# A change to a kernel

A Trainium2 kernel in raw Bass. Each change is traced through the code before it is run; then its result is given, and at the end why.

## The inputs

From the reference program:

~~~python
kernel_name = 'mk_flamingo_gated_d2_seqx_r8_3fe86b'
~~~

The reference program's inputs, by name, type and shape:

~~~text
x: float32 [16, 128, 256]
ctx_2048: float32 [16, 128, 256]
itok_BxS_0_1023: int32 [16, 128]
g_xattn: float32 [2]
g_ffn: float32 [2]
L0_xattn_ssm_kernel: float32 [16, 256]
L0_xattn_D: float32 [16]
L0_ffn_Wr: float32 [16, 256]
L0_ffn_bias: float32 [16]
L0_ffn_Wg: float32 [16, 256, 128]
L0_ffn_Wu: float32 [16, 256, 128]
L0_ffn_Wd: float32 [16, 128, 256]
L0_ffn_sWg: float32 [256, 128]
L0_ffn_sWu: float32 [256, 128]
L0_ffn_sWd: float32 [128, 256]
L1_xattn_W_kvc: float32 [256, 64]
L1_xattn_W_dq: float32 [256, 96]
L1_xattn_W_uq: float32 [96, 2048]
L1_xattn_W_qr: float32 [96, 1024]
L1_xattn_W_uk: float32 [64, 2048]
L1_xattn_W_kr: float32 [64, 64]
L1_xattn_W_uv: float32 [64, 2048]
L1_xattn_W_o: float32 [2048, 256]
L1_ffn_w1: float32 [682, 256]
L1_ffn_w3: float32 [682, 256]
L1_ffn_w2: float32 [256, 682]
~~~

## The kernel

This version passes the check below. Parts that the changes do not touch are left out, as marked.

~~~python
import concourse.bass as bass
from concourse import mybir
from contextlib import ExitStack
B, S, D = 16, 128, 256
NT = 16
DK = D // 128
E, I = 16, 128
NH0, HD0 = 16, 8
NB = 47
H, HD, KVC, QC, R = 16, 128, 64, 96, 64
HID = 682
NC = (HID + 127) // 128
LAST = HID - (NC - 1) * 128
NPAIR = HD0 * (HD0 + 1) // 2
PA = 21
PB = NPAIR - PA
LN_EPS = 1e-5
W_EPS = 1e-9
NEG = -1e30
LOOKBACK = 8
FFN_ROWS = (26, 27)
FFN_ABS = 8
FFN_SCALE = 11
TERNARY = (13, 14, 15, 20, 21, 22)
DVE_SUM = 256
EARLY = 10
GU_BANKS, Y_BANKS = (2, 5), (3, 4)
UP_BANKS = ((0, 1), (3, 4))
DOWN_BANKS = ((2, 5), (0, 1), (3, 4), (6, 7))
HALVES = 10
SUMS_DVE = (0, 1)
PARTNER = [(i + 16) % 32 for i in range(32)]
SCALE = 1.0 / (HD + R) ** 0.5
C_ID, C_COS, C_SIN, C_K4 = 0, 128, 256, 384
C_TRI, C_THR, C_IOTA, C_BLK, C_UP = 512, 768, 784, 800, 800 + NB
C_J = C_UP + 128
C_B = C_J + HD0
C_TOK = C_B + B
NCF = C_TOK + NT
def flamingo_kernel(nc, x, ctxd, segT, gates, ssm, ssmD, WrT, rbias, Wg, Wu, Wd, sWg, sWu, sWd,
                    Wkvc, Wdq, WuqT, Wqr, WukT, Wkr, WuvT, Wo, w1T, w3T, w2T, constf, out):
    f32, bf16, i32, u32 = mybir.dt.float32, mybir.dt.bfloat16, mybir.dt.int32, mybir.dt.uint32
    ALU = mybir.AluOpType
    ACT = mybir.ActivationFunctionType
    AX = mybir.AxisListType.X
    def diag(d):
        return (d * HD0 - d * (d - 1) // 2) * B
    ctx = ExitStack()
    with ctx:
        def sb(name, shape, dt=f32):
            return ctx.enter_context(nc.sbuf_tensor(name, shape, dt))
        def sem(name):
            return ctx.enter_context(nc.semaphore(name))
        cf = sb("cf", [128, NCF])
        cb = sb("cb", [128, 384], bf16)
        ident, cosT, sinT = cf[:, C_ID:C_ID + 128], cf[:, C_COS:C_COS + 128], cf[:, C_SIN:C_SIN + 128]
        identb, trib, placeb = cb[:, 0:128], cb[:, 128:256], cb[:, 256:384]
        onesb = sb("onesb", [128, 128], bf16)
        onesf = sb("onesf", [128, 128])
        X = sb("X", [128, NT, D])
        XN = sb("XN", [128, NT, D])
        CT = sb("CT", [128, DK, NT, 128])
        QT = sb("QT", [128, DK, NT, 128])
        WE = sb("WE", [128, (DK * E * 2 * I) + E * D])
        WGU = WE[:, 0:DK * E * 2 * I].rearrange("p (k e c) -> p k e c", k=DK, e=E)
        WD = WE[:, DK * E * 2 * I:].rearrange("p (e d) -> p e d", e=E)
# ... lines 67 to 70 left out
        gt = sb("gt", [128, 4])
        tg = sb("tg", [128, 4])
        WN = sb("WN", [QC, H // 2, 2, KVC])
        WRA, WRS = (WE[0:QC, lo:lo + 1024].rearrange("p (m a c) -> p m a c", m=H // 2, a=2) for lo in (9216, 10240))
        R2 = sb("R2", [128, 1536])
        CW = sb("CW", [128, H // 2, D])
# ... lines 77 to 90 left out
        small = sb("small", [128, 64])
# ... lines 92 to 99 left out
        AR = sb("AR", [128, 15872])
        def ar(lo, n):
            return AR[:, lo:lo + n]
        T = ar(0, 4096).rearrange("p (h l) -> p h l", h=NH0)
        kv = ar(8192, 2 * DK * NPAIR * B).rearrange("p (u k n) -> p u k n", u=2, k=DK)
# ... lines 105 to 110 left out
        RT = ar(6144, 2048)
        SG = 8192
# ... lines 113 to 134 left out
        Q = WE[:, 0:2048].rearrange("p (u h n) -> p u h n", u=2, h=2)
        P = WE[:, 2048:4096].rearrange("p (u i k) -> p u i k", u=2, i=8)
        PT = WE[:, 4096:6144].rearrange("p (u i k) -> p u i k", u=2, i=8)
# ... lines 138 to 141 left out
        OT = [v.rearrange("p (m b q) -> p m b q", m=H // 2, b=4) for v in (CTf, QTf)]
# ... lines 143 to 166 left out
        PSt = ctx.enter_context(nc.psum_tensor("PS", [128, 8, 512], f32))
        def bank(k, n=1):
            return PSt[:, k, :] if n == 1 else PSt[:, k:k + n, :]
        Xn = nc.dram_tensor("Xn", [NT * 128, D], f32, kind="Internal").ap()
        YG = nc.dram_tensor("YG", [NB * 128, D], f32, kind="Internal").ap()
        Z = nc.dram_tensor("Z", [NH0, 384], f32, kind="Internal").ap()
        Xm = nc.dram_tensor("Xm", [B, S, D], f32, kind="Internal").ap()
# ... lines 174 to 190 left out
        s.ident_in = sem("ident_in")
        s.zk_d = sem("zk_d")
        s.zk_out = sem("zk_out")
        s.const = sem("const")
# ... lines 195 to 214 left out
        s.small = sem("small")
        s.rstd1 = sem("rstd1")
        s.xn1 = sem("xn1")
        s.x_xp = sem("x_xp")
        s.x_T = sem("x_T")
        s.tg_ready = sem("tg_ready")
# ... lines 221 to 224 left out
        s.res1 = sem("res1")
# ... lines 226 to 265 left out
        s.kv_first = sem("kv_first")
# ... lines 267 to 270 left out
        s.prod_ready = sem("prod_ready")
# ... lines 272 to 308 left out
        s.ln1_stats = sem("ln1_stats")
# ... lines 310 to 322 left out
        ctx_in = [s.ctx0, s.ctx1, s.ctx2, s.ctx3]
        x_in = [s.x0, s.x1, s.x2, s.x3]
        yg_out = [s.yg0, s.yg1, s.yg2, s.yg3]
        def rope_sums(u, a):
            on_dve = u in SUMS_DVE
            earlier = [v for v in range(u) if (v in SUMS_DVE) == on_dve]
            count = sum(1 if v < HALVES else 2 for v in earlier)
            return (s.q_rd if on_dve else s.q_r), count + (1 if u < HALVES else a + 1)
        block = ctx.enter_context(nc.Block())
        @block.sync
        def _(sp):
            def rows_in(c):
                sp.dma_start(X[:, 4 * c:4 * c + 4, :], x[:, 4 * c:4 * c + 4, :]).then_inc(x_in[c], 16)
            def context_in(c):
                sp.dma_start(CT[:, :, 4 * c:4 * c + 4, :], ctxd[:, :, 4 * c:4 * c + 4, :]).then_inc(ctx_in[c], 16)
            def toeplitz_in(c):
                src = bass.AP(Z.tensor, 384 * 4 * c, [[1, 128], [384, 4], [1, 256]])
                sp.dma_start(T[:, 4 * c:4 * c + 4, :], src).then_inc(toep[c], 16)
# ... lines 341 to 343 left out
            rows_in(0)
            sp.dma_start(ident, constf[:, C_ID:C_ID + 128]).then_inc(s.ident_in, 16)
            sp.wait_ge(s.zk_d, 1)
            sp.dma_start(Z, zk[:, :]).then_inc(s.zk_out, 16)
# ... lines 348 to 354 left out
            context_in(2)
            sp.dma_start(cf[:, C_ID + 128:], constf[:, C_ID + 128:]).then_inc(s.const, 16)
            toeplitz_in(2)
            context_in(3)
# ... lines 359 to 375 left out
            for t in range(NT):
                if t < NT - 1:
                    sp.wait_ge(s.xn2, t + 1)
                else:
                    sp.wait_ge(s.xn2_last, 1)
                sp.dma_start(Xn[t * 128:(t + 1) * 128, :], XN[:, t, :]).then_inc(s.xn_out, 16)
            sp.wait_ge(s.out_ready, NT)
            for dst, src in ((uqT, WuqT), (ukT, WukT), (uvT, WuvT), (wo, Wo)):
                sp.dma_start(dst, src.rearrange("(h p) c -> p h c", p=128)).then_inc(s.ab_w, 16)
            for m in range(NB):
# ... lines 386 to 394 left out
                if m == 20:
                    sp.wait_ge(s.xm_out, 4 * HD0 * 16)
                if m >= 20 and m % 3 == 2 and (m - 20) // 3 < 8:
                    c = (m - 20) // 3
# ... lines 399 to 414 left out
        def _(act):
            act.dma_start(CT[:, :, 0:4, :], ctxd[:, :, 0:4, :]).then_inc(ctx_in[0], 16)
            act.dma_start(gt[:, :], gates.unsqueeze(0).to_broadcast([128, 4])).then_inc(s.small, 16)
            def normalise(t, signal):
                nc.scalar.activation(XN[:, t, :], X[:, t, :], ACT.Identity, bias=shift[:, t:t + 1],
                                     scale=rstd[:, t:t + 1]).then_inc(signal, 1)
            def squares(h):
                act.wait_ge(ctx_in[h // 4], 16)
                if h >= 2:
                    act.wait_ge(s.y_ready, h - 1)
                nc.scalar.activation(kv[:, h % 2, :, 0:HD0 * B], CT[:, :, h, :], ACT.Square).then_inc(s.kv_sq, 1)
            squares(0)
            squares(1)
            for c in range(5):
                if c < 4:
                    act.wait_ge(s.rstd1, 4 * c + 4)
                    for t in range(4 * c, 4 * c + 4):
                        normalise(t, s.xn1)
                if c >= 1:
                    for u in (2 * c - 2, 2 * c - 1):
                        act.wait_ge(s.x_xp, u + 1)
                        nc.scalar.activation(QT[:, :, 2 * u:2 * u + 2, :].rearrange("p k t n -> p t k n"),
                                             bank(6 + u % 2).rearrange("p (t k n) -> p t k n", t=2, k=DK), ACT.Copy).then_inc(s.x_T, 1)
                        if u == 1 or u == 4:
                            squares((2, 3)[u // 4])
            act.wait_ge(s.small, 16)
            nc.scalar.activation(tg[:, :], gt[:, :], ACT.Tanh).then_inc(s.tg_ready, 1)
            def shared_parts(g):
                act.wait_ge(s.sh_up, g + 1)
                nc.scalar.activation(shs[:, g, :], bank(UP_BANKS[g % 2][0]), ACT.Silu)
                if g >= 2:
                    act.wait_ge(s.sh_h, g - 1)
                nc.scalar.activation(shu[:, g % 2, :], bank(UP_BANKS[g % 2][1]), ACT.Copy).then_inc(s.sh_copied, 1)
            for t in range(NT):
                if t + 4 < NT:
                    squares(t + 4)
                if t < NT - 2:
                    act.wait_ge(s.rstd2, t + 1)
                    normalise(t, s.xn2)
                if t == NT - 3:
                    act.wait_ge(s.rstd2, t + 2)
                    normalise(t + 1, s.xn2)
                if 2 <= t < NT - 2:
                    act.wait_ge(s.res1, t + 3)
                    nc.scalar.activation(QT[:, :, t - 2, :], bank(6 + t % 2)[:, 256:512].rearrange("p (k n) -> p k n", k=DK),
                                         ACT.Copy).then_inc(s.xn2_T, 1)
            act.wait_ge(s.xn2_xp, 1)
            nc.scalar.activation(QT[:, :, 12:14, :], bank(5).rearrange("p (t k n) -> p k t n", t=2, k=DK), ACT.Copy).then_inc(s.xn2_T, 1)
            for i in range(2):
                act.wait_ge(s.xn2_xp, 2 + i)
                nc.scalar.activation(QT[:, :, 14 + i, :], bank(6 + i)[:, 0:256].rearrange("p (k n) -> p k n", k=DK), ACT.Copy).then_inc(s.xn2_T, 1)
            shared_parts(0)
            act.wait_ge(s.max_sub, 1)
            L = RT[:, 0:256]
# ... lines 469 to 472 left out
            for n in range(NB + 2):
                if n < NB:
# ... lines 475 to 477 left out
                    nc.scalar.activation(xgT[:, n % 2, :, :], bank(n % 2)[:, 0:256].rearrange("p (k t) -> p k t", k=DK),
                                         ACT.Copy).then_inc(s.xg_T, 1)
                m = n - 1
                if 0 <= m < NB:
# ... lines 482 to 486 left out
                if m >= 0:
                    act.wait_ge(s.y_blk, m + 1)
                    if m >= 4:
                        act.wait_ge(yg_out[m % 4], 16 * (m // 4))
                    nc.scalar.activation(yb[:, m % 4, :], bank(Y_BANKS[m % 2])[:, 0:D], ACT.Copy).then_inc(s.y_sb, 1)
            def latent(g, c):
                if c < 2:
                    act.wait_ge(s.xn3_xp, 2 * g + c + 1)
                    nc.scalar.activation(xbT[:, :, c * 256:(c + 1) * 256], bank(4 if g else 4 + c).rearrange("p (k n) -> p k n", k=DK),
                                         ACT.Copy).then_inc(s.xn3_T, 1)
                    if g == 0:
                        act.wait_ge(s.qc_ready if c else s.qc_first, 1)
                        nc.scalar.activation(qc[0][:, 256 * c:256 * c + 256], bank(2 + c)[0:QC, 0:256],
                                             ACT.Copy).then_inc(s.qc_sb if c else s.qc_left, 1)
                else:
                    act.wait_ge(s.qc_ready, g + 1)
                    nc.scalar.activation(qc[g % 2], bank(4)[0:QC, :], ACT.Copy).then_inc(s.qc_sb, 1)
            def q_nope(u):
                act.wait_ge(s.proj_n, u + 1)
                if u >= 2:
                    act.wait_ge(s.s_ready, 2 * u - 2)
                if u < HALVES:
                    nc.scalar.activation(Q[:, u % 2, 0, :], bank(2), ACT.Copy).then_inc(s.q_n, 1)
                    return
                nc.scalar.activation(Q[0:64, u % 2, 0, :], bank(2)[0:64, :], ACT.Copy)
                nc.scalar.activation(Q[64:128, u % 2, 1, :], bank(2)[64:128, :], ACT.Copy).then_inc(s.q_n, 1)
            act.wait_ge(s.ab_w, 8 * 16)
            nc.scalar.activation(Wkrs[:, :], Wkrs[:, :], ACT.Copy, scale=SCALE).then_inc(s.kr_w, 1)
            act.wait_ge(s.slots, 1)
            nc.scalar.activation(expsum[:, :], second[:, :], ACT.Exp)
            for c in range(4):
                act.wait_ge(s.kc_ready, c + 1)
                nc.scalar.activation(K01[0:64, :, 32 * c:32 * c + 32].rearrange("p b s -> p s b"),
                                     bank(c % 2)[0:64, :].rearrange("p (s b) -> p s b", b=B), ACT.Copy).then_inc(s.kc_sb, 1)
            for c in range(2):
                if c:
                    act.wait_ge(s.kr_ready, 2)
                    nc.scalar.activation(kr1, bank(1), ACT.Copy).then_inc(s.kr1_sb, 1)
                act.wait_ge(s.ab_ready, c + 1)
                nc.scalar.activation(WN[:, 4 * c:4 * c + 4, :, :], bank(4 + c)[0:QC, :].rearrange("p (m a c) -> p m a c", a=2, c=KVC),
                                     ACT.Copy, scale=SCALE).then_inc(s.ab_sb, 1)
            for c in range(4):
                act.wait_ge(s.cw_ready, c + 1)
                nc.scalar.activation(CW[:, 2 * c:2 * c + 2, :], bank(6 + c % 2).rearrange("p (m d) -> p m d", m=2),
                                     ACT.Copy).then_inc(s.cw_sb, 1)
            latent(0, 0)
            for c in range(2):
                act.wait_ge(s.kt_ready, c + 1)
                nc.scalar.activation(KVr[:, 8 * c:8 * c + 8, :], bank(6 + c).rearrange("p (b c) -> p b c", b=8), ACT.Copy).then_inc(s.kt_sb, 1)
            def split_rows(g, t):
                act.wait_ge(s.xn4_xp, 2 * g + t + 1)
                if g >= 2:
                    act.wait_ge(s.up_ready, NC * (g - 1))
                nc.scalar.activation(xp[g % 2][0][:, :, t * 256:(t + 1) * 256],
                                     bank(t if g else 4).rearrange("p (k n) -> p k n", k=DK), ACT.Copy).then_inc(s.split_hi, 1)
            latent(0, 1)
            q_nope(0)
            for u in range(34):
# ... lines 545 to 559 left out
                if 1 <= u < 33:
                    act.wait_ge(s.p_xp, u)
                    if u >= 3:
                        act.wait_ge(s.pv_ready, u - 2)
                    nc.scalar.activation(PT[:, (u - 1) % 2], bank(5, 2).rearrange("p a (i q) -> p (a i) q", i=4), ACT.Copy).then_inc(s.pt_sb, 1)
                if u >= 2:
                    act.wait_ge(s.pv_ready, u - 1)
                    if u - 2 >= 16:
                        act.wait_ge(s.op_ready, 8 * ((u - 2) // 8 - 1))
                    nc.scalar.activation(OT[(u - 2) // 8 % 2][:, (u - 2) % 8, :, :], bank(7).rearrange("p (b q) -> p b q", b=4),
                                         ACT.Copy).then_inc(s.ot_ready, 1)
                if g < 3 and m in (2, 4, 5):
                    latent(g + 1, (2, 4, 5).index(m))
                if u in FFN_ROWS:
                    split_rows(0, FFN_ROWS.index(u))
                if FFN_ABS <= u < FFN_ABS + 3:
                    i, w = u - FFN_ABS, (w1f, w3f, w2f)[u - FFN_ABS]
                    act.wait_ge(s.w_ffn, 64)
                    w = w.rearrange("p k n -> p (k n)")
                    nc.scalar.activation(wtmp[:, 0:w.shape[1]], w, ACT.Abs, accum_out=small[:, 32 + i:33 + i]).then_inc(s.abs_sum, 1)
                    act.wait_ge(s.abs_sum, i + 1)
            for n in range(4 * NC):
# ... lines 582 to 586 left out
                nc.scalar.activation(sl[0:m, n % 2, :], bank(2 + 2 * (n % 2))[0:m, :], ACT.Silu,
                                     scale=small[0:m, 40:41]).then_inc(s.up_silu, 1)
                act.wait_ge(s.g_ready, n + 1)
                if g >= 2 and c == 0:
                    act.wait_ge(s.dn_ready, 4 * (g - 1))
                nc.scalar.activation(gs[g % 2][0][0:m, c, :], gg[0:m, n % 2, :], ACT.Copy).then_inc(s.g_hi, 1)
                if c in (1, 2) and g < 3:
                    split_rows(g + 1, c - 1)
        @block.tensor
        def _(pe):
            mm = nc.tensor.matmul
            tr = nc.tensor.transpose
            pe.wait_ge(s.ident_in, 16)
            def transpose_rows(u):
                pe.wait_ge(s.xn1, 2 * u + 2)
                if u >= 2:
                    pe.wait_ge(s.x_T, u - 1)
                for t in range(2):
                    for k in range(DK):
                        ins = tr(bank(6 + u % 2)[:, (2 * t + k) * 128:(2 * t + k + 1) * 128],
                                 XN[:, 2 * u + t, k * 128:(k + 1) * 128], ident)
                ins.then_inc(s.x_xp, 1)
            def conv(h):
                if h == 0:
                    pe.wait_ge(s.kv_first, 1)
                else:
                    pe.wait_ge(s.kv_ready, h)
                pe.wait_ge(s.kv_sq, h + 1)
                if h % 4 == 0:
                    pe.wait_ge(toep[h // 4], 16)
                if h >= 2:
                    pe.wait_ge(s.prod_raw, h - 1)
                p = 3 * (h % 2)
                for lo, dst, n0, n in ((0, bank(p)[:, 0:PA * B], 0, PA * B), (0, bank(p + 2)[:, 0:PB * B], PA * B, PB * B),
                                       (1, bank(p + 1)[:, 0:PA * B], 0, PA * B),
                                       (1, bank(p + 2)[:, PB * B:2 * PB * B], PA * B, PB * B)):
                    for k in range(lo + 1):
                        ins = mm(dst, T[:, h, (lo - k) * 128:(lo - k + 1) * 128], kv[:, h % 2, k, n0:n0 + n],
                                 start=(k == 0), stop=(k == lo))
                ins.then_inc(s.y_ready, 1)
            def token_sum(t):
                pe.wait_ge(s.prod_ready, t + 1)
                if t == 0:
                    pe.wait_ge(s.x_T, NT // 2)
                if t >= 2:
                    pe.wait_ge(s.res1, t - 1)
                if t >= 6:
                    pe.wait_ge(s.xn2_T, t - 5)
                if t >= 4:
                    pe.wait_ge(s.xn2, t - 3)
                    for k in range(DK):
                        tr(bank(6 + t % 2)[:, 256 + k * 128:256 + (k + 1) * 128], XN[:, t - 4, k * 128:(k + 1) * 128], ident)
                for k, slots in enumerate(((0, 1, 2, 3), (0, 1, 2, 3, 6, 7))):
                    for i in slots:
                        ins = mm(bank(6 + t % 2)[:, k * 128:(k + 1) * 128], prod[:, t % 2, k, i * 128:(i + 1) * 128], ident,
                                 start=(i == 0), stop=(i == slots[-1]), is_transpose=True)
                ins.then_inc(s.out_ready, 1)
            def shared_up(g, c):
                if g >= 2:
                    pe.wait_ge(s.sh_copied, g - 1)
                for k in range(DK):
                    ins = mm(bank(UP_BANKS[g % 2][c]), sWgu[:, k, c, :], QT[:, k, 4 * g:4 * g + 4, :].rearrange("p t n -> p (t n)"),
                             start=(k == 0), stop=(k == DK - 1))
                if c:
                    ins.then_inc(s.sh_up, 1)
            def logits(lo, hi):
                for t in range(lo, hi):
                    for k in range(DK):
                        ins = mm(bank(2)[:, t * E:(t + 1) * E], QT[:, k, t, :], Wr[:, k, :], start=(k == 0), stop=(k == DK - 1))
                return ins
            for h in range(NT + 1):
                if h < NT:
                    conv(h)
                else:
                    pe.wait_ge(s.shared_w, 5 * 16)
                    pe.wait_ge(s.xn2_T, EARLY)
                    pe.wait_ge(s.prod_raw, NT - 1)
                    logits(0, EARLY).then_inc(s.lg_ready, 1)
                for u in ((0, 1, 2, 3), (4, 5, 6, 7))[h] if h < 2 else ():
                    transpose_rows(u)
                if h >= 1:
                    token_sum(h - 1)
            def shared_down(g):
                pe.wait_ge(s.sh_h, g + 1)
                for t in range(4):
                    ins = mm(bank(DOWN_BANKS[g][t // 2])[:, (t % 2) * 256:(t % 2 + 1) * 256], shs[:, g, t * 128:(t + 1) * 128], sWdn[:, :],
                             start=True, stop=True)
                ins.then_inc(s.sh_dn, 1)
            def turn_rows(t, b3, lo):
                for k in range(DK):
                    ins = tr(bank(b3)[:, lo + k * 128:lo + (k + 1) * 128], XN[:, t, k * 128:(k + 1) * 128], ident)
                return ins
# ... lines 679 to 682 left out
            pe.wait_ge(s.xn2, 15)
            pe.wait_ge(s.res1, NT - 1)
            turn_rows(14, 6, 0).then_inc(s.xn2_xp, 1)
            pe.wait_ge(s.xn2_T, 12)
            logits(EARLY, 12)
            shared_up(0, 0)
            pe.wait_ge(s.xn2_last, 1)
            pe.wait_ge(s.res1, NT)
            turn_rows(15, 7, 0).then_inc(s.xn2_xp, 1)
            pe.wait_ge(s.xn2_T, 14)
# ... lines 693 to 724 left out
            def spread():
                pe.wait_ge(s.spread, 1)
                pe.wait_ge(s.sh_res, 4)
                for v in range(4):
                    ins = mm(bank(6)[:, v * B:(v + 1) * B], SP4[:, v, :], cf[:, C_B:C_B + B], start=True, stop=True)
                ins.then_inc(s.spread_ps, 1)
# ... lines 731 to 733 left out
            for n in range(NB + 2):
# ... lines 735 to 759 left out
                if 0 <= m < NB:
# ... lines 761 to 763 left out
                    mm(bank(Y_BANKS[m % 2])[:, 0:D], hT[:, m % 2, :], WD[:, bass.ds(experts.pop(m), 1), :].rearrange("p e d -> p (e d)"),
                       start=True, stop=True).then_inc(s.y_blk, 1)
            spread()
            LATENT = (2, 4, 5)
            def latent(g, c):
# ... lines 769 to 772 left out
                if c < 2:
# ... lines 774 to 782 left out
                    if g == 0:
# ... lines 784 to 786 left out
                        for k in range(DK):
                            ins = mm(bank(2 + c)[0:QC, 0:256], Wdqs[:, k, :], xbT[:, k, c * 256:(c + 1) * 256],
                                     start=(k == 0), stop=(k == DK - 1))
                        ins.then_inc(s.qc_ready if c else s.qc_first, 1)
                else:
                    pe.wait_ge(s.xn3_T, 2 * g + 2)
# ... lines 793 to 795 left out
            def project(u):
                g, m = u // 8, u % 8
                if m == 0:
                    pe.wait_ge(s.qc_sb, g + 1)
                if u:
                    pe.wait_ge(s.q_n, u)
                    mm(bank(2), WN[:, m, :, :].rearrange("p a c -> p (a c)"), qc[g % 2], start=True, stop=True).then_inc(s.proj_n, 1)
                    pe.wait_ge(s.rope_read, u)
                mm(bank(3), (WRS if u < HALVES else WRA)[:, m, :, :].rearrange("p a c -> p (a c)"), qc[g % 2], start=True, stop=True).then_inc(s.proj, 1)
                if u == 0:
                    mm(bank(2), WN[:, m, :, :].rearrange("p a c -> p (a c)"), qc[g % 2], start=True, stop=True).then_inc(s.proj_n, 1)
# ... lines 807 to 838 left out
            def transpose_probs(u):
                pe.wait_ge(s.p_norm, u + 1)
                if u >= 1:
                    pe.wait_ge(s.pt_sb, u)
                for i in range(8):
                    ins = tr(bank(5 + i // 4)[:, (i % 4) * 128:(i % 4 + 1) * 128], P[:, u % 2, i, :], ident)
                ins.then_inc(s.p_xp, 1)
            def attend(u):
                g = u // 8
                pe.wait_ge(s.pt_sb, u + 1)
                if u >= 1:
                    pe.wait_ge(s.ot_ready, u)
                for b in range(4):
                    for a in range(2):
                        ins = mm(bank(7)[64 * a:64 * a + 64, b * 128:(b + 1) * 128], KVr[:, 4 * g + b, :], PT[:, u % 2, 4 * a + b, :],
                                 start=True, stop=True)
                ins.then_inc(s.pv_ready, 1)
            def out_piece(i, b3):
                g, b, half = i // 8, i % 8 // 2, i % 2
                pe.wait_ge(s.ot_ready, 8 * (g + 1))
                for m in range(H // 2):
                    ins = mm(bank(b3)[:, 0:128], OT[g % 2][:, m, b, :], CW[:, m, half * 128:(half + 1) * 128],
                             start=(m == 0), stop=(m == H // 2 - 1))
                ins.then_inc(s.op_ready, 1)
            def keys_rope(c):
                for half in range(2):
                    b = 8 * c + 4 * half
                    ins = mm(bank(c)[64 * half:64 * half + 64, :], Wkrs[:, :], K01[0:64, b:b + 4, :].rearrange("p b s -> p (b s)"),
                             start=True, stop=True)
                ins.then_inc(s.kr_ready, 1)
# ... lines 869 to 900 left out
            def keys_transposed():
                pe.wait_ge(s.cw_sb, 4)
                for c in range(2):
                    for i in range(8):
                        ins = tr(bank(6 + c)[:, i * 64:(i + 1) * 64], K01[0:64, 8 * c + i, :], ident[0:64, 0:64])
                    ins.then_inc(s.kt_ready, 1)
            def rows(g, t):
                pe.wait_ge(s.xn4, 4 * g + 2 * t + 2)
                if g >= 2:
                    pe.wait_ge(s.split_lo, 2 * (g - 1) + t + 1)
                for b in range(2):
                    for k in range(DK):
                        ins = tr(bank(t if g else 4)[:, k * 256 + b * 128:k * 256 + (b + 1) * 128], x3n[:, 2 * t + b, k * 128:(k + 1) * 128], ident)
                ins.then_inc(s.xn4_xp, 1)
# ... lines 915 to 932 left out
            def down(g, b):
                pe.wait_ge(s.g_lo, NC * (g + 1))
                if g == 0 and b < 2:
                    pe.wait_ge(s.res3, 31 + b)
                else:
                    pe.wait_ge(s.yout, 4 * g + b - 1)
                for c in range(NC):
                    m = min(128, HID - c * 128)
                    for q, part in enumerate(gs[g % 2]):
                        ins = mm(bank(6 + b % 2)[:, 0:D], part[0:m, c, b * 128:(b + 1) * 128], w2q[0:m, c, :],
                                 start=(c == 0 and q == 0), stop=(c == NC - 1 and q == 1))
                ins.then_inc(s.dn_ready, 1)
# ... lines 945 to 953 left out
            for u in range(34):
# ... lines 955 to 967 left out
                if u >= 10:
                    v = u - 1
                    if v // 8 < 3 and v % 8 in LATENT[0:2]:
                        pe.wait_ge(s.xn3_T, 2 * (v // 8 + 1) + LATENT.index(v % 8) + 1)
                    elif v // 8 < 3 and v % 8 == LATENT[2]:
                        pe.wait_ge(s.qc_sb, v // 8 + 2)
                    elif v == FFN_SCALE:
                        pe.wait_ge(s.scale_sb, 1)
                    elif v in FFN_ROWS:
                        pe.wait_ge(s.split_lo, FFN_ROWS.index(v) + 1)
                    elif v >= 10:
                        pe.wait_ge(s.res3, u - 10)
# ... lines 980 to 991 left out
                if u == FFN_SCALE:
                    pe.wait_ge(s.abs_sum, 3)
                    pe.wait_ge(s.res3, u - 9)
                    mm(bank(4)[:, 0:3], onesf[:, :], small[:, 32:35], start=True, stop=True).then_inc(s.scale_r, 1)
            for n in range(4 * NC):
                g, c = n // NC, n % NC
# ... lines 998 to 1026 left out
        def _(pool):
# ... lines 1028 to 1033 left out
            done = [0]
            def rsqrt(lo, n, wait, value, signal, shifted=False, added=False):
                pool.wait_ge(wait, value)
                if added:
                    tt(rstd[:, lo:lo + n], rstd[:, lo:lo + n], mhalf[:, lo:lo + n], ALU.pow).then_inc(signal, 1)
                    return
                nc.gpsimd.tensor_scalar(rstd[:, lo:lo + n], mv[:, lo:lo + n, 1], LN_EPS, None, ALU.add).then_inc(s.pool, 1)
                done[0] += 1
                pool.wait_ge(s.pool, done[0])
                ins = tt(rstd[:, lo:lo + n], rstd[:, lo:lo + n], mhalf[:, lo:lo + n], ALU.pow)
                if not shifted:
                    ins.then_inc(signal, 1)
                    return
                ins.then_inc(s.pool, 1)
                nc.gpsimd.tensor_scalar(shift[:, lo:lo + n], mv[:, lo:lo + n, 0], -1.0, None, ALU.mult).then_inc(s.pool, 1)
                done[0] += 2
                pool.wait_ge(s.pool, done[0])
                tt(shift[:, lo:lo + n], shift[:, lo:lo + n], rstd[:, lo:lo + n], ALU.mult).then_inc(signal, n)
            def products(h):
                pool.wait_ge(ctx_in[h // 4], 16)
                if h == 2:
                    pool.wait_ge(s.kv_first, 1)
                if h >= 2:
                    pool.wait_ge(s.y_ready, h - 1)
                for d in range(1, HD0):
                    n = (HD0 - d) * B
                    ins = tt(kv[:, h % 2, :, diag(d):diag(d) + n], CT[:, :, h, 0:n], CT[:, :, h, d * B:], ALU.mult)
                ins.then_inc(s.kv_ready, 1)
            rsqrt(0, 4, s.ln1_stats, 1, s.rstd1, True)
            products(1)
            for c in range(1, 4):
                rsqrt(4 * c, 4, s.ln1_stats, c + 1, s.rstd1, True)
            for h in range(NT):
                if h + 2 < NT:
                    products(h + 2)
                if h % 2 and h >= 3:
                    rsqrt(h - 3, 2, s.ln2_stats, h - 1, s.rstd2, True)
            rsqrt(NT - 2, 1, s.ln2_stats, NT - 1, s.rstd2, True)
            rsqrt(NT - 1, 1, s.ln2_stats, NT, s.rstd2)
            def shared_product(g):
                pool.wait_ge(s.sh_copied, g + 1)
                tt(shs[:, g, :], shs[:, g, :], shu[:, g % 2, :], ALU.mult).then_inc(s.sh_h, 1)
            def chained(ins):
                ins.then_inc(s.pool, 1)
                done[0] += 1
                pool.wait_ge(s.pool, done[0])
            shared_product(0)
            pool.wait_ge(s.exp_r, 1)
            pool.wait_ge(s.expsum, 1)
            pool.wait_ge(s.tg_ready, 1)
            chained(nc.gpsimd.tensor_scalar(expsum[:, :], expsum[:, :], W_EPS, 1.0, ALU.mult, ALU.add))
            chained(tt(expsum[:, :], expsum[:, :], second[:, :], ALU.add))
# ... lines 1086 to 1107 left out
            def gather(b):
                if b >= 4:
                    pool.wait_ge(s.res2, b - 3)
                for q in range(2):
                    pool.indirect_dma_start(out=gb[:, b % 4, q, :], out_offset=None, in_=YG,
                                            in_offset=bass.IndirectOffsetOnAxis(ap=slotB[:, q, b:b + 1], axis=0)).then_inc(gat[b % 4], 16)
# ... lines 1114 to 1153 left out
        def _(dve):
# ... lines 1155 to 1159 left out
            def link(ins):
                steps[0] += 1
                ins.then_inc(s.dve, 1)
                dve.wait_ge(s.dve, steps[0])
            def stats(t, wait_last, signal):
                link(nc.vector.bn_stats(st[:, t, :], X[:, t, :]))
                ins = nc.vector.bn_aggr(mv[:, t, :], st[:, t, :])
                if signal is not None:
                    ins.then_inc(signal, 1)
            def normalise(t, dst):
                return ts(dst, X[:, t, :], mv[:, t, 0:1], rstd[:, t:t + 1], ALU.subtract, ALU.mult)
            def both(first, step, n):
                (part, parts), (half, halves) = first.ap[0], first.ap[1]
                return bass.AP(first.tensor, first.offset, [[part, parts], [half, halves], [step, 2], [1, n]])
            nc.vector.memset(zk[:, :], 0.0).then_inc(s.zk_set, 1)
            dve.wait_ge(s.ssm, 32)
            tt(zk[:, 127:128], zk[:, 127:128], dsb[:, :], ALU.add).then_inc(s.zk_d, 1)
            for c in range(4):
                dve.wait_ge(x_in[c], 16)
                for t in range(4 * c, 4 * c + 4):
                    stats(t, None, s.ln1_stats if t == 4 * c + 3 else None)
                if c == 0:
                    dve.wait_ge(ctx_in[0], 16)
                    for d in range(1, HD0):
                        n = (HD0 - d) * B
                        ins = tt(kv[:, 0, :, diag(d):diag(d) + n], CT[:, :, 0, 0:n], CT[:, :, 0, d * B:], ALU.mult)
                    ins.then_inc(s.kv_first, 1)
            dve.wait_ge(s.ident_in, 16)
            dve.wait_ge(s.const, 16)
            link(nc.vector.tensor_copy(identb, ident))
            link(nc.vector.tensor_copy(trib, cf[:, C_UP:C_UP + 128]))
            link(nc.vector.tensor_copy(placeb, cf[:, C_K4:C_K4 + 128]))
            L = RT[:, 0:256].rearrange("p (t e) -> p t e", t=NT)
            top = R2[:, 0:128].rearrange("p (t v) -> p t v", t=NT)
            idx = R2[:, 128:256].bitcast(u32).rearrange("p (t v) -> p t v", t=NT)
            idf = R2[:, 256:288].rearrange("p (v t) -> p v t", v=2)
            oh = RT[:, 256:768].rearrange("p (v t e) -> p v t e", v=2, t=NT)
            def biased(lo, hi):
                return tt(L[:, lo:hi, :], bank(2)[:, lo * E:hi * E].rearrange("p (t e) -> p t e", e=E),
                          rb[:, :].unsqueeze(1).to_broadcast([128, hi - lo, E]), ALU.add)
            def largest(lo, hi):
                for t in range(lo, hi):
                    ins = nc.vector.max(top[:, t, :], L[:, t, :])
                return ins
            def indices(lo, hi):
                for t in range(lo, hi):
                    ins = nc.vector.max_index(idx[:, t, :], top[:, t, :], L[:, t, :])
                return ins
            def onehots(lo, hi):
                link(nc.vector.tensor_copy(idf[:, :, lo:hi].rearrange("p v t -> p t v"), idx[:, lo:hi, 0:2]))
                for v in range(2):
                    ins = tt(oh[:, v, lo:hi, :], idf[:, v, lo:hi].unsqueeze(2).to_broadcast([128, hi - lo, E]),
                             cf[:, C_IOTA:C_IOTA + E].unsqueeze(1).to_broadcast([128, hi - lo, E]), ALU.is_equal)
                return ins
            for h in range(NT + 1):
                if h < NT:
                    dve.wait_ge(s.y_ready, h + 1)
                    if h % 2 == 0:
                        dve.wait_ge(s.x_T, h // 2 + 1)
                    if h >= 2:
                        dve.wait_ge(s.out_ready, h - 1)
                    pr, q = prod[:, h % 2, :, :], QT[:, :, h, :]
                    p = 3 * (h % 2)
                    tt(pr[:, :, 0:HD0 * B], bank(p, 2)[:, :, 0:HD0 * B], q, ALU.mult)
                    for d in range(1, HD0):
                        n = (HD0 - d) * B
                        if d <= 2:
                            y = bank(p, 2)[:, :, diag(d):diag(d) + n]
                        else:
                            o = diag(d) - PA * B
                            y = bank(p + 2)[:, 0:2 * PB * B].rearrange("p (k n) -> p k n", k=2)[:, :, o:o + n]
                        ins = tt(both(pr[:, :, d * 144:d * 144 + n], 1024 - 272 * d, n),
                                 y.unsqueeze(2).to_broadcast([128, DK, 2, n]), both(q[:, :, 0:n], d * B, n), ALU.mult)
                    ins.then_inc(s.prod_raw, 1)
                t = h - 1
                if t == NT - 1:
                    dve.wait_ge(s.lg_ready, 1)
                    dve.wait_ge(s.shared_w, 5 * 16)
                    link(biased(0, EARLY))
                    link(largest(0, EARLY))
                if 0 <= t < NT:
                    if t == 0:
                        dve.wait_ge(s.tg_ready, 1)
                    dve.wait_ge(s.out_ready, t + 1)
                    stt(X[:, t, :], bank(6 + t % 2)[:, 0:256], tg[:, 0:1], X[:, t, :], ALU.mult, ALU.add).then_inc(s.res1, 1)
                if h < NT:
                    dve.wait_ge(s.prod_raw, h + 1)
# ... lines 1247 to 1249 left out
                if 0 <= t < NT:
                    dve.wait_ge(s.res1, t + 1)
                    stats(t, None, s.ln2_stats)
            indices(0, 6)
            dve.wait_ge(s.rstd2, NT)
            normalise(NT - 1, XN[:, NT - 1, :]).then_inc(s.xn2_last, 1)
            link(indices(6, EARLY))
            onehots(0, EARLY)
# ... lines 1258 to 1266 left out
            def ob(ap):
                return ap.unsqueeze(2).to_broadcast([128, 16, 16])
            def mb(ap):
                return ap.unsqueeze(1).to_broadcast([128, 16, 16])
# ... lines 1271 to 1307 left out
            def shared_residual(g):
                dve.wait_ge(s.sh_dn, g + 1)
                for c in range(2):
                    t = 4 * g + 2 * c
                    ins = stt(X[:, t:t + 2, :], bank(DOWN_BANKS[g][c]).rearrange("p (t d) -> p t d", t=2), tg[:, 2:3],
                              X[:, t:t + 2, :], ALU.mult, ALU.add)
                ins.then_inc(s.sh_res, 1)
# ... lines 1315 to 1323 left out
            def pick(n):
                e = dve.value_load(eid[0:1, n:n + 1], min_val=0, max_val=E - 1)
                if n >= 3:
                    dve.wait_ge(s.gu_ready, n - 2)
                nc.vector.tensor_copy(wgu[n % 3], WGU[:, :, bass.ds(e, 1), :].rearrange("p k e c -> p k (e c)")).then_inc(s.picked_w, 1)
# ... lines 1329 to 1334 left out
            def mask(c, step):
                d = R2[:, 0:512].rearrange("p (b k) -> p b k", b=4)
                if step == 0:
                    link(tt(d, cf[:, C_K4:C_K4 + 128].unsqueeze(1).to_broadcast([128, 4, 128]),
                            segf[:, 4 * c:4 * c + 4].unsqueeze(2).to_broadcast([128, 4, 128]), ALU.subtract))
                elif step == 1:
                    link(tt(d, d, d, ALU.mult))
                else:
                    ts(maskb[:, 4 * c:4 * c + 4, :], d, (LOOKBACK / 2.0) ** 2, NEG, ALU.is_gt, ALU.mult).then_inc(s.mask, 1)
                    dve.wait_ge(s.mask, c + 1)
# ... lines 1345 to 1370 left out
            def row(b):
                dve.wait_ge(s.rstd3, b + 1)
                if b >= 4:
                    dve.wait_ge(s.xn3_xp, 2 * (b // 4))
                normalise(b, xb[:, b % 4, :]).then_inc(s.xn3, 1)
# ... lines 1376 to 1388 left out
            def probs_scaled(u):
                dve.wait_ge(s.exp_done, 2 * u + 2)
                link(nc.vector.reciprocal(ri[:, u % 2, :], rs[:, u % 2, :]))
                tt(P[:, u % 2], P[:, u % 2], ri[:, u % 2, :].unsqueeze(2).to_broadcast([128, 8, 128]), ALU.mult).then_inc(s.p_norm, 1)
            def residual(i, b3):
                b, half = 4 * (i // 8) + i % 8 // 2, i % 2
                dve.wait_ge(s.op_ready, i + 1)
                x_ = X[:, b, half * 128:(half + 1) * 128]
                stt(x_, bank(b3)[:, 0:128], tg[:, 1:2], x_, ALU.mult, ALU.add).then_inc(s.res3, 1)
                if half:
                    dve.wait_ge(s.res3, i + 1)
                    stats(b, None, s.d_stats if b % 4 == 3 else None)
            sc = small[:, 40:43]
            def scales():
                dve.wait_ge(s.scale_r, 1)
                ts(sc, bank(4)[:, 0:3], 1.0 / (HID * D), None, ALU.mult).then_inc(s.scale_sb, 1)
                dve.wait_ge(s.scale_sb, 1)
            def thresholds():
                link(ts(small[:, 43:46], sc, 0.5, None, ALU.mult))
                link(ts(small[:, 46:49], sc, -0.5, None, ALU.mult))
                link(nc.vector.reciprocal(small[:, 50:51], sc[:, 0:1]))
                link(ts(small[:, 50:51], small[:, 50:51], 0.5, None, ALU.mult))
                link(tt(small[:, 49:50], sc[:, 0:1], sc[:, 1:2], ALU.mult))
                link(tt(small[:, 49:50], small[:, 49:50], sc[:, 2:3], ALU.mult))
                link(ts(small[:, 49:50], small[:, 49:50], tg[:, 3:4], 2.0, ALU.mult, ALU.mult))
            def ternary(i, half):
                w, q, n = ((w1f, w1q, DK * HID), (w3f, w3q, DK * HID), (w2f, w2q, NC * D))[i]
                w, q = w.rearrange("p k n -> p (k n)"), q.rearrange("p k n -> p (k n)")
                low = wtmp[:, 0:n]
                if not half:
                    link(ts(low, w, small[:, 46 + i:47 + i], None, ALU.is_lt))
                    return
                stt(q, w, small[:, 43 + i:44 + i], low, ALU.is_gt, ALU.subtract).then_inc(s.ternary, 1)
                dve.wait_ge(s.ternary, i + 1)
# ... lines 1423 to 1436 left out
            def keys_add(c, half):
                b, k = 8 * c + 4 * half, 64 * half
                for lo, dst in ((64, K01), (0, K10)):
                    ins = tt(dst[lo:lo + 64, b:b + 4, :].rearrange("p b s -> p (b s)"), turned[0][k:k + 64, :],
                             turned[1][k:k + 64, :], ALU.add)
                ins.then_inc(s.kr_sb, 1)
            def rows(g):
                dve.wait_ge(s.rstd4, g + 1)
                if g >= 1:
                    dve.wait_ge(s.xn4_xp, 2 * g)
                for b in range(4):
                    normalise(4 * g + b, x3n[:, b, :]).then_inc(s.xn4, 1)
            def split_rows(g, t):
                h = slice(t * 256, (t + 1) * 256)
                dve.wait_ge(s.split_hi, 2 * g + t + 1)
                tt(xp[g % 2][1][:, :, h], bank(t if g else 4).rearrange("p (k n) -> p k n", k=DK), xp[g % 2][0][:, :, h],
                   ALU.subtract).then_inc(s.split_lo, 1)
            def output(g, b, b3):
                dve.wait_ge(s.dn_ready, 4 * g + b + 1)
                stt(X[:, 4 * g + b, :], bank(b3)[:, 0:D], small[:, 49:50], X[:, 4 * g + b, :], ALU.mult, ALU.add).then_inc(s.yout, 1)
# ... lines 1457 to 1536 left out
_OUT = (B, S, D)
def _rotation_order():
    import numpy as np
    r = np.arange(R)
    return r % 16 + 16 * (r // 32) + R // 2 * (r % 32 // 16)
# ... lines 1542 to 1544 left out
    cf = np.zeros((128, NCF), np.float32)
# ... lines 1546 to 1561 left out
def kernel(x, ctx_2048, itok_BxS_0_1023, g_xattn, g_ffn, L0_xattn_ssm_kernel, L0_xattn_D, L0_ffn_Wr, L0_ffn_bias,
# ... lines 1563 to 1569 left out
    def t(a):
        return np.ascontiguousarray(np.asarray(a).T)
    def tiles(a):
        return np.ascontiguousarray(np.asarray(a).reshape(B, NH0, HD0, D).transpose(2, 0, 1, 3)).reshape(128, NT, D)
    def back(a, axis):
        a = np.asarray(a)
        halves = a.reshape(a.shape[:axis] + (DK, 128) + a.shape[axis + 1:])
        return np.ascontiguousarray(np.flip(halves, axis + 1)).reshape(a.shape)
    cf = _constants()
# ... lines 1579 to 1588 left out
    for name, a in given.items():
        a = np.ascontiguousarray(a)
        arrays[f"in_{name}"] = a
        args.append(nc.dram_tensor(f"in_{name}", a.shape, mybir.dt.from_np(a.dtype), kind="ExternalInput").ap())
    args.append(nc.dram_tensor("out_0", _OUT, mybir.dt.float32, kind="ExternalOutput").ap())
# ... lines 1594 to 1597 left out
~~~

## The check

Each version is built for the chip and then run in the instruction-level simulator with its race detector on. The run must end, and the outputs must be finite and agree with the reference within bounds. A version can fail by a data race, a semaphore race, a deadlock, NaN or inf, wrong values, a read of memory that it has not written, or a refusal by the build. The simulator fills memory that was never written with NaN and refuses most reads of bytes that still belong to an earlier tile.

## Change 1, to the kernel above

~~~diff
--- before.py
+++ after.py
@@ -24,6 +24,7 @@
 TERNARY = (13, 14, 15, 20, 21, 22)
 DVE_SUM = 256
 EARLY = 10
+ROW_STEPS = (0, 1, 3, 4)
 GU_BANKS, Y_BANKS = (2, 5), (3, 4)
 UP_BANKS = ((0, 1), (3, 4))
 DOWN_BANKS = ((2, 5), (0, 1), (3, 4), (6, 7))
@@ -425,20 +426,21 @@
                 nc.scalar.activation(kv[:, h % 2, :, 0:HD0 * B], CT[:, :, h, :], ACT.Square).then_inc(s.kv_sq, 1)
             squares(0)
             squares(1)
-            for c in range(5):
-                if c < 4:
-                    act.wait_ge(s.rstd1, 4 * c + 4)
-                    for t in range(4 * c, 4 * c + 4):
-                        normalise(t, s.xn1)
-                if c >= 1:
-                    for u in (2 * c - 2, 2 * c - 1):
-                        act.wait_ge(s.x_xp, u + 1)
-                        nc.scalar.activation(QT[:, :, 2 * u:2 * u + 2, :].rearrange("p k t n -> p t k n"),
-                                             bank(6 + u % 2).rearrange("p (t k n) -> p t k n", t=2, k=DK), ACT.Copy).then_inc(s.x_T, 1)
-                        if u == 1 or u == 4:
-                            squares((2, 3)[u // 4])
-            act.wait_ge(s.small, 16)
-            nc.scalar.activation(tg[:, :], gt[:, :], ACT.Tanh).then_inc(s.tg_ready, 1)
+            for c in range(4):
+                act.wait_ge(s.rstd1, 4 * c + 4)
+                for t in range(4 * c, 4 * c + 4):
+                    normalise(t, s.xn1)
+                if c == 2:
+                    squares(4)
+                for t in range(4 * c, 4 * c + 4):
+                    act.wait_ge(s.x_xp, t + 1)
+                    nc.scalar.activation(QT[:, :, t, :], bank(6 + t % 2)[:, 256:512].rearrange("p (k n) -> p k n", k=DK),
+                                         ACT.Copy).then_inc(s.x_T, 1)
+                if c == 0:
+                    act.wait_ge(s.small, 16)
+                    nc.scalar.activation(tg[:, :], gt[:, :], ACT.Tanh).then_inc(s.tg_ready, 1)
+                if c < 2:
+                    squares(2 + c)
             def shared_parts(g):
                 act.wait_ge(s.sh_up, g + 1)
                 nc.scalar.activation(shs[:, g, :], bank(UP_BANKS[g % 2][0]), ACT.Silu)
@@ -446,8 +448,8 @@
                     act.wait_ge(s.sh_h, g - 1)
                 nc.scalar.activation(shu[:, g % 2, :], bank(UP_BANKS[g % 2][1]), ACT.Copy).then_inc(s.sh_copied, 1)
             for t in range(NT):
-                if t + 4 < NT:
-                    squares(t + 4)
+                if t + 5 < NT:
+                    squares(t + 5)
                 if t < NT - 2:
                     act.wait_ge(s.rstd2, t + 1)
                     normalise(t, s.xn2)
@@ -597,14 +599,12 @@
             mm = nc.tensor.matmul
             tr = nc.tensor.transpose
             pe.wait_ge(s.ident_in, 16)
-            def transpose_rows(u):
-                pe.wait_ge(s.xn1, 2 * u + 2)
-                if u >= 2:
-                    pe.wait_ge(s.x_T, u - 1)
-                for t in range(2):
-                    for k in range(DK):
-                        ins = tr(bank(6 + u % 2)[:, (2 * t + k) * 128:(2 * t + k + 1) * 128],
-                                 XN[:, 2 * u + t, k * 128:(k + 1) * 128], ident)
+            def transpose_row(t):
+                pe.wait_ge(s.xn1, t + 1)
+                if t >= 2:
+                    pe.wait_ge(s.x_T, t - 1)
+                for k in range(DK):
+                    ins = tr(bank(6 + t % 2)[:, 256 + k * 128:256 + (k + 1) * 128], XN[:, t, k * 128:(k + 1) * 128], ident)
                 ins.then_inc(s.x_xp, 1)
             def conv(h):
                 if h == 0:
@@ -626,8 +626,8 @@
                 ins.then_inc(s.y_ready, 1)
             def token_sum(t):
                 pe.wait_ge(s.prod_ready, t + 1)
-                if t == 0:
-                    pe.wait_ge(s.x_T, NT // 2)
+                if t + 1 in ROW_STEPS:
+                    pe.wait_ge(s.x_T, 4 * ROW_STEPS.index(t + 1) + 4)
                 if t >= 2:
                     pe.wait_ge(s.res1, t - 1)
                 if t >= 6:
@@ -662,8 +662,12 @@
                     pe.wait_ge(s.xn2_T, EARLY)
                     pe.wait_ge(s.prod_raw, NT - 1)
                     logits(0, EARLY).then_inc(s.lg_ready, 1)
-                for u in ((0, 1, 2, 3), (4, 5, 6, 7))[h] if h < 2 else ():
-                    transpose_rows(u)
+                if h in ROW_STEPS:
+                    c = ROW_STEPS.index(h)
+                    if c >= 2:
+                        pe.wait_ge(s.res1, h - 1)
+                    for t in range(4 * c, 4 * c + 4):
+                        transpose_row(t)
                 if h >= 1:
                     token_sum(h - 1)
             def shared_down(g):
@@ -1059,12 +1063,12 @@
                     n = (HD0 - d) * B
                     ins = tt(kv[:, h % 2, :, diag(d):diag(d) + n], CT[:, :, h, 0:n], CT[:, :, h, d * B:], ALU.mult)
                 ins.then_inc(s.kv_ready, 1)
-            rsqrt(0, 4, s.ln1_stats, 1, s.rstd1, True)
-            products(1)
-            for c in range(1, 4):
+            for c in range(4):
                 rsqrt(4 * c, 4, s.ln1_stats, c + 1, s.rstd1, True)
+                if c < 3:
+                    products(c + 1)
             for h in range(NT):
-                if h + 2 < NT:
+                if 3 < h + 2 < NT:
                     products(h + 2)
                 if h % 2 and h >= 3:
                     rsqrt(h - 3, 2, s.ln2_stats, h - 1, s.rstd2, True)
@@ -1174,21 +1178,17 @@
             nc.vector.memset(zk[:, :], 0.0).then_inc(s.zk_set, 1)
             dve.wait_ge(s.ssm, 32)
             tt(zk[:, 127:128], zk[:, 127:128], dsb[:, :], ALU.add).then_inc(s.zk_d, 1)
-            for c in range(4):
+            def row_stats(c):
                 dve.wait_ge(x_in[c], 16)
                 for t in range(4 * c, 4 * c + 4):
                     stats(t, None, s.ln1_stats if t == 4 * c + 3 else None)
-                if c == 0:
-                    dve.wait_ge(ctx_in[0], 16)
-                    for d in range(1, HD0):
-                        n = (HD0 - d) * B
-                        ins = tt(kv[:, 0, :, diag(d):diag(d) + n], CT[:, :, 0, 0:n], CT[:, :, 0, d * B:], ALU.mult)
-                    ins.then_inc(s.kv_first, 1)
-            dve.wait_ge(s.ident_in, 16)
-            dve.wait_ge(s.const, 16)
-            link(nc.vector.tensor_copy(identb, ident))
-            link(nc.vector.tensor_copy(trib, cf[:, C_UP:C_UP + 128]))
-            link(nc.vector.tensor_copy(placeb, cf[:, C_K4:C_K4 + 128]))
+            dve.wait_ge(ctx_in[0], 16)
+            for d in range(1, HD0):
+                n = (HD0 - d) * B
+                ins = tt(kv[:, 0, :, diag(d):diag(d) + n], CT[:, :, 0, 0:n], CT[:, :, 0, d * B:], ALU.mult)
+            ins.then_inc(s.kv_first, 1)
+            row_stats(0)
+            row_stats(1)
             L = RT[:, 0:256].rearrange("p (t e) -> p t e", t=NT)
             top = R2[:, 0:128].rearrange("p (t v) -> p t v", t=NT)
             idx = R2[:, 128:256].bitcast(u32).rearrange("p (t v) -> p t v", t=NT)
@@ -1214,8 +1214,7 @@
             for h in range(NT + 1):
                 if h < NT:
                     dve.wait_ge(s.y_ready, h + 1)
-                    if h % 2 == 0:
-                        dve.wait_ge(s.x_T, h // 2 + 1)
+                    dve.wait_ge(s.x_T, h + 1)
                     if h >= 2:
                         dve.wait_ge(s.out_ready, h - 1)
                     pr, q = prod[:, h % 2, :, :], QT[:, :, h, :]
@@ -1231,6 +1230,14 @@
                         ins = tt(both(pr[:, :, d * 144:d * 144 + n], 1024 - 272 * d, n),
                                  y.unsqueeze(2).to_broadcast([128, DK, 2, n]), both(q[:, :, 0:n], d * B, n), ALU.mult)
                     ins.then_inc(s.prod_raw, 1)
+                if h < 2:
+                    row_stats(2 + h)
+                if h == 4:
+                    dve.wait_ge(s.ident_in, 16)
+                    dve.wait_ge(s.const, 16)
+                    link(nc.vector.tensor_copy(identb, ident))
+                    link(nc.vector.tensor_copy(trib, cf[:, C_UP:C_UP + 128]))
+                    link(nc.vector.tensor_copy(placeb, cf[:, C_K4:C_K4 + 128]))
                 t = h - 1
                 if t == NT - 1:
                     dve.wait_ge(s.lg_ready, 1)
~~~

### Trace

1. The hunks in order.
- Constant `ROW_STEPS = (0, 1, 3, 4)` is added.
- ACT prologue: four groups of normalise plus one-row copies from `bank(6 + t % 2)[:, 256:512]` to `QT[:, :, t, :]` (`x_T` now ends at 16, not 8). `tg` tanh moves into c=0. `squares(2)`, `(3)`, `(4)` move.
- ACT main loop: `squares(t + 5)` replaces `squares(t + 4)`.
- PE: `transpose_row(t)` replaces `transpose_rows(u)`. `token_sum` waits on `x_T` at steps 1, 3, 4. The head loop issues rows at h in `ROW_STEPS`, with a `res1` wait for c>=2.
- Pool: `products(1..3)` are interleaved with the four rsqrt groups; the later loop starts at `products(4)`.
- DVE: the head-0 products come first, then `row_stats(0)`, `(1)`. Groups 2 and 3 run at h=0, 1, the constant copies to `cb` at h=4, and the wait is now `x_T >= h + 1`.

2. Coverage and shapes. ACT squares run 0, 1, 2, 3, 4, then t+5 for t=0..10, giving 5..15: each head once, in order, so `kv_sq` = h+1 means head h. Pool has 1, 2, 3, then h+2 for h=2..13, giving 4..15; `3 < h + 2` rejects 2 and 3, so `kv_ready` = h means head h. A copy moves [128, 2, 128] on both sides. ACT reads PSUM as fp32 and writes SBUF, which is legal.

3. Can PE and ACT meet in bank 6 or 7 during rows? Row t waits `x_T >= t - 1`, the copy of row t-2, the last user of that upper half. Row 2 waits 1, row 9 waits 8, row 15 waits 14. ACT waits `x_xp >= t + 1`; PE may then write only row t+1, in the other bank, until `x_T` rises. Closed.

4. Can `token_sum` write the lower half while ACT reads the upper half? The Trainium skill says different columns of one bank and quadrant still collide, so this matters. `token_sum(0)` waits `x_T >= 4 * 1 + 4 = 8`, all rows issued so far. `token_sum(1)` follows on PE with no row between. `token_sum(2)` waits 12 and `token_sum(3)` waits 16. From t=4 on, no first-norm copy remains, and the upper half is reused only from that point.

5. Can rows 8..15 be written while DVE reads a token sum? At h=3, `pe.wait_ge(s.res1, h - 1)` is `res1 >= 2`: sums 0 and 1 (banks 6, 7) have been read. `token_sum(2)` follows, in bank 6. At h=4 the wait is `res1 >= 3`, so its read is over before row 12 enters bank 6. DVE reads sum 2 only after `out_ready >= 3`, itself behind `x_T >= 12`, so ACT and DVE do not overlap there either. Sum 3 has the same cover from `x_T >= 16`. Bits: transposes to the upper half never run inside the accumulation of a sum, since PE issues each group whole.

6. Deadlock, first trips. DVE gives `kv_first`, then `ln1_stats` 1 and 2. Pool: rsqrt group 0, `products(1)`, group 1, `products(2)` (needs `kv_first`, `y_ready >= 1`). PE `conv(0)` needs `kv_first`, `kv_sq` 1 and toep 0: free. ACT c=0 gets `rstd1` 4, rows 0..3 go through, tanh, `squares(2)` needs `y_ready` 1: met. DVE h=0 needs `y_ready` 1, `x_T` 1, gives `prod_raw` 1, then `ln1_stats` 3. PE h=1: `conv(1)` has `kv_ready` 1 and `kv_sq` 2; rows 4..7 use `rstd1` 8. ACT then runs `squares(3)` with `y_ready` 2.

7. Does DVE h=1 stall? It needs `y_ready` 2 and `x_T` 2, issues `row_stats(3)`, then waits `tg_ready` and `out_ready` 1. `token_sum(0)` needs `prod_ready` 1 (from h=0) and `x_T` 8, which of the row stats needs only `ln1_stats` 2. So it proceeds. PE `conv(2)` needs `kv_ready` 2, `kv_sq` 3, `prod_raw` 1. DVE h=2 needs `y_ready` 3, then `out_ready` 2, where `token_sum(1)` needs `prod_ready` 2. `res1` reaches 2.

8. Steps 3 and 4. `conv(3)` needs `kv_ready` 3: `products(3)` follows rsqrt group 2 (`ln1_stats` 3) and `y_ready` 2. `kv_sq` 4 is there. ACT c=2 does four normalises, then `squares(4)` waits `y_ready` 3, from `conv(2)`, which needs no later ACT work. Rows 8..11 then flow. `conv(4)` needs `kv_ready` 4: Pool passes group 3 on `ln1_stats` 4, issued at DVE h=1. `res1` 3 comes from DVE h=3 after `token_sum(2)`. ACT c=3 serves rows 12..15 and `token_sum(3)` gets 16. No cycle.

9. Does ACT's later loop stall with t+5? t=0: `squares(5)` needs `y_ready` 4; `rstd2` 1 needs Pool h=3, `products(5)` on `y_ready` 4 and `ln2_stats` 2. `token_sum(4)` then gets `xn2` 1. Middle t=6: `squares(11)` needs `y_ready` 10, i.e. `conv(9)`, whose `kv_sq` 10 came at t=4; before it `token_sum(7)` needs `xn2` 4 and `xn2_T` 2, both from steps by t=3. Last, t=10: `squares(15)` needs `y_ready` 14, `conv(13)`, whose square came at t=8. Progress holds.

10. SBUF reuse. `kv` slot 0: `products(2)` and `squares(2)` wait `y_ready` 1; `squares(4)` waits 3; DVE's head-0 writes precede Pool's through `kv_first`. The residual writes X row 0 after `out_ready` 1, behind `x_T` 8, behind the normalises of rows 0..7; row 2 stands behind 12, rows from 3 behind 16. `mv`: second stats of row 0 follow `res1`, hence `rstd1`, which Pool raises after its last `mv` read. `rstd` and `shift` rows 0, 1 are rewritten after `ln2_stats` 2, whose chain includes those normalises. XN row 0 is rewritten after ACT has waited `x_xp` 16. QT row h is read behind `x_T >= h + 1`; its overwrite at ACT step t for row t-2 waits `res1 >= t + 3`, beyond that head's products.

11. Moved constants. `ident_in` and `const` waits travel with the three copies to h=4. The first printed DVE reader of `cf` iota is `onehots`, after the loop; PE has its own `ident_in` wait. The moved stats use `link`, whose count `steps[0]` follows issue order. `tg` is written before `tg_ready`, and DVE waits at t=0.

12. Unseen: SP lines 348 to 354 and 359 to 375, and the DVE lines that raise `prod_ready`. The diff leaves them alone, and no printed line outside the diff waits on `x_T`, `xn1` or `x_xp`.

13. Weighing. No fault was found. The riskiest access is rows 8..15 going into banks 6 and 7 between token sums; `res1 >= h - 1` before the rows and `x_T >= 12` and `16` after them close it. The forecast is a pass, with the residual doubt in unprinted waits.

Verdict before the run: it passes the check (chance of passing: 90 in 100).

### Result

The version passed the check.

## Why change 1 passed

A near version failed with a data race:

~~~text
PsumBankConflict: PSUM bank conflict (core 0): PE WRITE(PS) and the earlier Activation READ(PS) both use PSUM bank 6, partitions 0-31, and nothing orders them: the earlier instruction is Activation instruction #21 and engine PE is only synchronized with Activation instructions through #20.
Prior Instruction I-341 : ACT Activation wait:S[x_xp]>=7 out=[dt.float32@QT_set+768:[[4096, 128], [2048, 2], [1, 128]]] in=[dt.float32@PS_set+3328:[[4096, 128], [1, 256]], 0, 1, 0] func=ActivationFunctionType.Copy  update:S[x_T]++1
[cut]
~~~

From that version to this one:

~~~diff
--- before.py
+++ after.py
@@ -627,6 +627,6 @@
             def token_sum(t):
                 pe.wait_ge(s.prod_ready, t + 1)
-                if t == 4:
-                    pe.wait_ge(s.x_T, NT)
+                if t + 1 in ROW_STEPS:
+                    pe.wait_ge(s.x_T, 4 * ROW_STEPS.index(t + 1) + 4)
                 if t >= 2:
                     pe.wait_ge(s.res1, t - 1)
@@ -665,4 +665,6 @@
                 if h in ROW_STEPS:
                     c = ROW_STEPS.index(h)
+                    if c >= 2:
+                        pe.wait_ge(s.res1, h - 1)
                     for t in range(4 * c, 4 * c + 4):
                         transpose_row(t)
~~~

The easiest place to break is banks 6 and 7, which now hold first-norm rows in columns 256 to 511 and token sums in columns 0 to 255. The deciding rule comes from the Trainium skill's PSUM page and the message: two engines on one bank and quadrant need ordering, even at different columns.

Row 7, the last row before `token_sum(0)`, waits only for `x_T >= 6`, the copy of row 5. In the near version `token_sum` has its `x_T` wait only at `if t == 4:`. Its reported reader waits `S[x_xp]>=7` and writes `QT_set+768`, so it is the copy of row 6 out of bank 6. PE is synchronized only through Activation #20, one short of that copy. The PE write is likely the first one of `token_sum(0)`.

In this version `4 * ROW_STEPS.index(t + 1) + 4` gives 8, 12 and 16 for sums 0, 2 and 3, so every copy issued so far has finished.

The reverse order is held by `pe.wait_ge(s.res1, h - 1)`: 2 before row 8 and 3 before row 12. Without it, `conv(3)` guarantees only `prod_raw >= 2`, which DVE raises before it reads sum 1, so row 9 could meet that read in bank 7. That second conflict was not run on its own.

The trace in hindsight. The forecast was right. Steps 4 and 5 decided it, and they name the two waits by which this version differs from the failing one. Recounted: `x_T` 8, 12, 16 before sums 0, 2, 3; `res1` 2 and 3 before rows 8 and 12; squares 0 to 4 then 5 to 15; products 1 to 3 then 4 to 15; `squares(15)` on `y_ready` 14. Step 7 rested on the left-out lines that raise `prod_ready`. The pass settles step 12's doubt about unseen waits for the checker. The chip was not run.

To carry over. When row transposes and sums on PE come to share a PSUM bank at different columns, check at each switch that PE waits for the other engine's last read: the ACT copies before a sum, and the DVE residual before a row.
